# A change to a kernel

A Trainium2 kernel in raw Bass. Each change is traced through the code before it is run; then its result is given, and at the end why.

## The inputs

From the reference program:

~~~python
kernel_name = 'mk_seq_preln_d1_jaxref_r4_f6ece6'
~~~

The reference program's inputs, by name, type and shape:

~~~text
L0_attn_x: float32 [2, 2048, 256]
L0_attn_W1q: float32 [256, 256]
L0_attn_b1q: float32 [256]
L0_attn_W2q: float32 [256, 256]
L0_attn_b2q: float32 [256]
L0_attn_W1k: float32 [256, 256]
L0_attn_b1k: float32 [256]
L0_attn_W2k: float32 [256, 256]
L0_attn_b2k: float32 [256]
L0_attn_W1v: float32 [256, 256]
L0_attn_b1v: float32 [256]
L0_attn_W2v: float32 [256, 256]
L0_attn_b2v: float32 [256]
L0_attn_ln_w: float32 [256]
L0_attn_ln_b: float32 [256]
L0_ffn_tile_sigs: float32 [8, 32]
L0_ffn_W: float32 [8, 256, 256]
L0_ffn_b: float32 [8, 256]
~~~

## The kernel

This version passes the check below. Parts that the changes do not touch are left out, as marked.

~~~python
from contextlib import ExitStack
import concourse.bass as bass
from concourse import mybir
F32 = mybir.dt.float32
F32R = mybir.dt.float32r
I32 = mybir.dt.int32
ALU = mybir.AluOpType
ACT = mybir.ActivationFunctionType
AX_X = mybir.AxisListType.X
P = 128
NB = 2
T = 2048
# ... lines 13 to 15 left out
CH = GT // P
PER = T // GT
STEPS = NB * PER
LAST = STEPS - 1
NT = 8
# ... lines 21 to 43 left out
def mk_seq_kernel(nc, x, w1, w2, bias_cols, rows3, sigs2, ffn_w, ffn_b, pe, out):
# ... lines 45 to 48 left out
    with ExitStack() as ctx:
# ... lines 50 to 106 left out
        ring = [ps(f"ring{i}") for i in range(3)]
        sc_ps = ps("sc_ps")
        o_ps = [ps(f"o_ps{i}") for i in range(2)]
        s_ps = ps("s_ps")
        w_ps = ps("w_ps")
# ... lines 112 to 148 left out
        q_lo = sem("q_lo")
        eye_set = sem("eye_set")
        k_hi = sem("k_hi")
        k_lo = sem("k_lo")
# ... lines 153 to 155 left out
        ktok_hi = sem("ktok_hi")
        ktok_lo = sem("ktok_lo")
        scores = sem("scores")
        sc_mask = sem("sc_mask")
# ... lines 160 to 226 left out
        past = sb("past", [P, CLASSES * NT])
        passed = sb("passed", [P, 1])
        classes = sb("classes", [P, 1])
        column = sb("column", [P, 1], I32)
        tile_i = sb("tile_i", [1, SLOTS], I32)
        slot_i = sb("slot_i", [P, NB, NJ], I32)
        in_h32 = h32[:, :, :].rearrange("p m n -> p (m n)")
        attention = ExitStack()
        hT = attention.enter_context(nc.sbuf_tensor("hT", [P, 6, 2, GT], F32R))
        peT = hT[0:2 * DP, 4:6].rearrange("p m a n -> p (m a n)")
        attention.close()
        H_ROWS = 6 * GT // ROW
        T_ROWS = 12 * GT // ROW
        ALL_ROWS = H_ROWS + T_ROWS
        REUSED = SLOTS - ALL_ROWS
        in_hT = sb("slot_rows", [P, T_ROWS, ROW])
        def row_buf(n):
            i = n % ALL_ROWS
            if i < H_ROWS:
                return in_h32[:, i * ROW:i * ROW + ROW]
            return in_hT[:, i - H_ROWS]
        LOADS = 8
        PAIRS = (SLOTS - AMID) // 2
        assert AMID + 2 * PAIRS == SLOTS
        def t_bank(n):
            return sc_ps if n < AHEAD else ring[1]
        def pair_t(m):
            return [ring[0], sc_ps, ring[1]][m % 3]
        Y_BANKS = 5
        def pair_y(m):
            return [ring[2], w_ps, o_ps[1], s_ps, o_ps[0]][m % Y_BANKS]
        def pair_xb(m, a):
            if m % XB < 2:
                return xnT[:, m % XB].rearrange("p k n -> p (k n)")[:, a * GT:a * GT + GT]
            return xb_all[:, m % XB * 2 - 4:m % XB * 2 - 2].rearrange("p r a n -> p (r a n)")[:, a * GT:a * GT + GT]
        def pair_rows(m):
            i = (AMID + 2 * m) % ALL_ROWS
            if i + 2 <= H_ROWS:
                return in_h32[:, i * ROW:i * ROW + 2 * ROW].rearrange("p (b d) -> p b d", b=2)
# ... lines 266 to 272 stand in the diff
            return [q_eye[:, k, j:CH, 0, :], q_low[:, k, j:CH, :]]
        off_at = [0, 3 * P, 5 * P]
        sc_off = ktok[:, :, :, :].rearrange("p a c d -> p a (c d)")
        sc_bank = [sc_ps[:, 0:4 * P], ring[2][:, 0:3 * P], ring[0][:, 0:2 * P], ring[0][:, 2 * P:3 * P]]
        last_o = [o_ps[0], o_ps[1], s_ps, o_ps[0]]
        def dense_rows(e):
            return xres[LAST % XR][:, CH - DENSE + e, :]
        rconst = sem("rconst")
        tiles_in = sem("tiles_in")
        rv = sem("rv")
        rp = sem("rp")
        tile_less = sem("tile_less")
        tile_set = sem("tile_set")
        ones_set = sem("ones_set")
        wf_t = sem("wf_t")
        wf_hi = sem("wf_hi")
        wf_lo = sem("wf_lo")
        slot_in = [sem(f"slot_in{i}") for i in range(LOADS)]
        xnb_done = sem("xnb_done")
        xb_t = sem("xb_t")
        xb_hi = sem("xb_hi")
        xb_lo = sem("xb_lo")
        y_ps = sem("y_ps")
        y_done = sem("y_done")
        sent = [sem(f"sent{i}") for i in range(2)]
        dense_ps = sem("dense_ps")
        dense_done = sem("dense_done")
        dense_sent = sem("dense_sent")
        gate_dve = sem("gate_dve")
        block = ctx.enter_context(nc.Block())
        def alone(eng, gate):
            eng.sem_inc(gate, 1)
        def cols(c):
            return slice(c * P, (c + 1) * P)
        def splits_before(s, c):
            return SPLITS * (s // PER) + CH * (s % PER) + c
        def has_state(s, c):
            return s % PER > 0 or c > 0
        def tiles_turned(s):
            return min(s, 3) + max(0, min(s - 3, 1)) * 2 + max(0, s - 4)
# ... lines 313 to 381 left out
        def _(te):
# ... lines 383 to 387 left out
                                         stop=stop and k == n - 1 and i == 2, skip_group_check=check)
                return last
            def wpair(m, k, n0, n1):
                return [w_sp[:, m, a, k, n0:n1] for a in range(2)]
            def kept_busy(n):
                for i in range(n):
                    te.matmul(ring[2][:, :], warm_r[:, 0:P], warm_r[:, :], start=True, stop=True)
            def first_transposes():
                te.wait_ge(xn_half, 1)
                for k in range(KC):
                    for c in range(2):
                        te.transpose(ring[k][:, cols(c)], xn[:, c, cols(k)], ident[:, :])
                kept_busy(WARM[1])
                te.wait_ge(xn_done, 1)
                for k in range(KC):
                    for c in range(2, CH):
                        last = te.transpose(ring[k][:, cols(c)], xn[:, c, cols(k)], ident[:, :])
                    last.then_inc(fill, 1)
            def front_transposes(s):
                te.wait_ge(xn_done, s + 1)
                te.wait_ge(v_sum, 2 * s)
                for k in range(KC):
                    for c in range(CH):
                        last = te.transpose(ring[k][:, cols(c)], xn[:, c, cols(k)], ident[:, :])
                    last.then_inc(fill, 1)
            tiles = []
            def tile_number():
                n = len(tiles)
                if n < SLOTS:
                    if n == 0:
                        te.wait_ge(tiles_in, 16)
                    tiles.append(te.value_load(tile_i[0:1, n:n + 1], min_val=0, max_val=(NT - 1) * C))
            def bank_free(s, m):
                te.wait_ge(h_lo_dve, PARTS * s + m + 1)
            def front_h(s, ms, first):
                for m in ms:
                    if 4 <= s < 8:
                        tile_number()
                        tile_number()
# ... lines 427 to 433 stand in the diff
                        te.wait_ge(w_lo, m // 2)
                    for k in range(KC):
                        if m == 0:
                            te.wait_ge(xnT_lo, 2 * s + 1 + k)
                        last = mm3(ring[(2 + m) % 3][:, :], [wpair(m // 2, k, m % 2 * P, m % 2 * P + P)],
                                   [[xnT[:, a, k, :] for a in range(2)]], start=k == 0, stop=k == KC - 1)
                    last.then_inc(fill, 1)
            def rests_made(s, which):
                te.wait_ge(h_lo_dve, PARTS * s + 2 * which + 2)
            def front_qk(s, which, first):
                rests_made(s, which)
                if first:
                    te.wait_ge(w_lo, 3 + which)
                for j in (2 * which, 2 * which + 1):
                    if j < 3:
                        bank_free(s, 3 + j)
                    else:
                        te.wait_ge(q_lo, 2 * s + 1)
                    mm3(ring[(8 + j) % 3][:, :], [wpair(3 + which, k, j % 2 * P, j % 2 * P + P) for k in range(KC)],
                        [[hT[:, 2 * which + k, a, :] for a in range(2)] for k in range(KC)]).then_inc(fill, 1)
            def front_v(s, first):
                rests_made(s, 2)
                if first:
                    te.wait_ge(w_lo, 5)
                for j in range(2):
                    if j == 0:
                        te.wait_ge(q_lo, 2 * s + 2)
                    else:
                        te.wait_ge(k_lo, 2 * s + 1)
                    for c in (2 * j, 2 * j + 1):
                        last = mm3(ring[j][:, c % 2 * C:c % 2 * C + C],
# ... lines 465 to 478 stand in the diff
                    both = kept[c][:, :].rearrange("p (a n) -> p a n", a=2)
                    for k in range(KC):
                        wide = both[:, :, 0:P] if k else kept[c][:, 0:2 * P].rearrange("p (a n) -> p a n", a=2)
                        k_hi_c, k_lo_c = [kT[:, a, k, cols(c)] for a in range(2)]
                        te.matmul(wide, k_hi_c, q_eye[:, k, c], start=k == 0, stop=False, skip_group_check=True)
                        te.matmul(o, k_hi_c, q_low[:, k, c, :], start=False, stop=False, skip_group_check=True)
                        last = te.matmul(wide, k_lo_c, q_eye[:, k, c], start=False, stop=k == KC - 1,
                                         skip_group_check=True)
                    last.then_inc(scores, 1)
            def back_chunk(s, c):
                back_state(s, c)
                back_scores(s, c)
            def back_state(s, c):
                i = CH * s + c
                if i >= 2:
                    te.wait_ge(o_sq, i - 1)
                o = o_ps[c % 2][:, 0:C]
                seen = has_state(s, c)
                if seen:
                    te.wait_ge(s_lo, splits_before(s, c))
                    mm3(o, [q_chunk(k, c) for k in range(KC)],
                        [[state[:, a, k * C:k * C + C] for a in range(2)] for k in range(KC)], stop=False)
                if c == 0:
                    te.wait_ge(v_lo, 2 * s + 2)
                vs = [vtok[:, a, c, :] for a in range(2)]
                if not seen:
                    te.wait_ge(zeroed, s // PER + 1)
                if state_kept(s, c):
                    te.wait_ge(ktok_lo, CH * s + c + 1)
                    for k in range(KC):
                        last = mm3(s_ps[:, k * C:k * C + C], [[ktok[:, a, c, cols(k)] for a in range(2)]], [vs],
                                   start=False, check=True)
                    last.then_inc(s_ready, 1)
            def back_scores(s, c):
                if c == 0:
                    te.wait_ge(sc_lo, s + 1)
                mm3(o_ps[c % 2][:, 0:C], [[scT[:, a, cols(c)] for a in range(2)]],
                    [[vtok[:, a, c, :] for a in range(2)]], start=not has_state(s, c)).then_inc(o_ready, 1)
            def tile_weights(t):
                te.wait_ge(tile_set, t + 1)
                if t:
                    te.wait_ge(wf_lo, t)
                for k in range(KC):
                    for o in range(KC):
                        last = te.transpose(w_ps[:, k * C + o * P:k * C + o * P + P],
                                            tile_stage[t % 2][:, o, cols(k)], ident[:, :])
                last.then_inc(wf_t, 1)
            def route_scores():
                te.wait_ge(rv, SIGNED)
                te.wait_ge(table_in, 16)
                for j in range(NJ):
                    last = te.matmul(sc_ps[:, j * NT:j * NT + NT], peT[:, cols(j)], sgn_r[:, :],
                                     start=True, stop=True)
                last.then_inc(rp, 1)
            def route_counts():
                te.wait_ge(rv, MATCHED)
                te.wait_ge(rconst, 5)
                oh = onehot[:, :, :].rearrange("p t j -> p (t j)")
                te.matmul(sc_ps[:, 128:256], lower[:, :], oh, start=True, stop=True)
                te.matmul(sc_ps[:, 256:384], ones[:, :], oh, start=True, stop=True).then_inc(rp, 1)
            te.wait_ge(warm_set, 1)
            kept_busy(WARM[0])
            te.wait_ge(consts, 2)
            first_transposes()
            kept_busy(WARM[2])
            front_h(0, range(4), True)
            route_scores()
            front_h(0, (4, 5), True)
            front_qk(0, 0, True)
            front_qk(0, 1, True)
# ... lines 549 to 555 stand in the diff
                if i < Y_BANKS:
                    te.wait_ge(y_done, AMID + PAIRS + i - Y_BANKS + 1)
                else:
                    te.wait_ge(dense_done, 2 * (i - Y_BANKS + 1))
                mm3(pair_y(PAIRS + i)[:, :], [[pair_xb(PAIRS, a)[:, cols(2 * e + k)] for a in range(2)] for k in range(KC)],
                    [[wf[:, a, k, 2 * g * C:2 * g * C + 2 * C] for a in range(2)] for k in range(KC)]
                    ).then_inc(dense_ps, 1)
            def last_scores(j):
                if j == 0:
                    te.wait_ge(q_lo, 2 * STEPS)
                    te.wait_ge(k_lo, 2 * STEPS)
                    te.wait_ge(sc_lo, LAST)
                    te.wait_ge(xb_lo, AHEAD)
                elif j == 2:
                    te.wait_ge(v_sum, 2 * STEPS - 1)
                last = mm3(sc_bank[j].rearrange("p (c n) -> p c n", n=P),
                           [[kT[:, a, k, cols(j)] for a in range(2)] for k in range(KC)],
                           [q_from(k, j) for k in range(KC)])
                if j != 2:
                    last.then_inc(scores, 1)
            def last_state(c):
                if c == 0:
                    te.wait_ge(s_lo, splits_before(LAST, 0))
                i = CH * LAST + c
                if c < 2:
                    te.wait_ge(o_sq, i - 1)
                elif c == 3:
                    te.wait_ge(o_cen, i - 2)
                mm3(last_o[c][:, 0:C], [q_chunk(k, c) for k in range(KC)],
                    [[state[:, a, k * C:k * C + C] for a in range(2)] for k in range(KC)], stop=False)
            def last_out(c):
                if c == 0:
                    te.wait_ge(v_lo, 2 * STEPS)
                    te.wait_ge(off_lo, 3)
                    te.wait_ge(sc_lo, STEPS)
                pairs = []
                for j in range(c):
                    at = off_at[j] + (c - j - 1) * P
                    pairs.append([sc_off[:, a, at:at + P] for a in range(2)])
# ... lines 595 to 606 left out
                    te.wait_ge(xb_lo, n)
                for k in range(KC):
                    last = te.transpose(t_bank(n)[:, cols(k)], xn[:, n % CH, cols(k)], ident[:, :])
                last.then_inc(xb_t, 1)
            def slot_products(n):
                te.wait_ge(xb_lo, n + 1)
                if n == 0:
                    te.wait_ge(wf_lo, NT)
                else:
                    te.wait_ge(y_done, n)
                mm3(w_ps[:, 0:C], [[xb_all[:, n % XB, a, cols(k)] for a in range(2)] for k in range(KC)],
                    [[wf[:, a, k, bass.ds(tiles[n], C)] for a in range(2)] for k in range(KC)]).then_inc(y_ps, 1)
            def pair_transposes(m):
                te.wait_ge(xnb_done, AMID + 2 * m + 2)
                if m == 0:
                    te.wait_ge(off_lo, 3)
                    te.wait_ge(diagonal, CH - 1)
                elif m == 2:
                    te.wait_ge(xb_lo, AMID)
                elif m > 2:
                    te.wait_ge(xb_lo, AMID + m - 2)
                for i in range(4):
                    last = te.transpose(pair_t(m)[:, cols(i)], xn[:, (AMID + 2 * m + i // 2) % CH, cols(i % 2)], ident[:, :])
                last.then_inc(xb_t, 1)
            def pair_products(m):
                te.wait_ge(xb_lo, AMID + m + 1)
                if m == 0:
                    te.wait_ge(off_lo, 3)
                    te.wait_ge(diagonal, CH - 1)
                elif m == 1:
                    te.wait_ge(y_done, AMID)
                elif m < Y_BANKS:
                    te.wait_ge(o_cen, CH * STEPS)
                else:
                    te.wait_ge(y_done, AMID + m - Y_BANKS + 1)
                for h in range(2):
                    t = tiles[AMID + 2 * m + h]
                    last = mm3(pair_y(m)[:, h * C:h * C + C],
                               [[pair_xb(m, a)[:, cols(2 * h + k)] for a in range(2)] for k in range(KC)],
# ... lines 646 to 652 stand in the diff
                front_h(s + 1, (1,), False)
                back_chunk(s, 1)
                front_h(s + 1, (2, 3), False)
                if s == 3:
                    tile_weights(3)
                elif s > 3:
                    tile_weights(s + 1)
                else:
                    tile_weights(s)
                back_chunk(s, 2)
                front_h(s + 1, (4, 5), False)
                if s == 3:
                    tile_weights(4)
                back_chunk(s, 3)
# ... lines 667 to 675 stand in the diff
            back_scores(s, 0)
            front_h(LAST, (1,), False)
            slot_transposes(0)
            back_chunk(s, 1)
            front_h(LAST, (2, 3), False)
            slot_products(0)
            slot_transposes(1)
            back_chunk(s, 2)
            front_h(LAST, (4,), False)
            slot_products(1)
            slot_transposes(2)
            front_h(LAST, (5,), False)
            back_chunk(s, 3)
            slot_products(2)
            slot_transposes(3)
            front_qk(LAST, 0, False)
            slot_products(3)
            slot_transposes(4)
            front_qk(LAST, 1, False)
            slot_products(4)
            slot_transposes(5)
            front_v(LAST, False)
            slot_products(5)
            last_scores(0)
            slot_transposes(6)
            last_scores(1)
            last_scores(2)
            last_scores(3)
            last_state(0)
            last_state(1)
            slot_products(6)
            slot_transposes(7)
            last_out(0)
            last_out(1)
            last_state(2)
            slot_products(7)
            slot_transposes(8)
            last_out(2)
            last_state(3)
            slot_products(8)
            last_out(3)
            pair_transposes(0)
# ... lines 718 to 726 left out
        def _(act):
# ... lines 728 to 731 left out
            def xnT_rounded(s):
                for k in range(KC):
                    act.wait_ge(fill, FILLS * s + 1 + k)
                    nc.scalar.copy(xnT[:, 0, k, :], ring[k][:, :]).then_inc(xnT_hi, 1)
            def hidden(s, m):
                act.wait_ge(fill, FILLS * s + 3 + m)
                full = ring[(2 + m) % 3][:, :]
                nc.scalar.activation(full, ring[(2 + m) % 3][:, :], ACT.Gelu,
# ... lines 740 to 742 left out
            def q_rounded(s, j):
# ... lines 744 to 746 left out
                nc.scalar.activation(q_eye[:, j, :, 0, :], ring[(8 + j) % 3][:, :].rearrange("p (c n) -> p c n", c=CH),
                                     ACT.Identity,
                                     bias=b2c[:, Q, j:j + 1]).then_inc(q_hi, 1)
            def k_rounded(s, j):
                act.wait_ge(fill, FILLS * s + 11 + j)
                nc.scalar.activation(kT[:, 0, j, :], ring[(10 + j) % 3][:, :], ACT.Identity,
# ... lines 753 to 756 left out
            def scores_rounded(s):
                if s < LAST:
                    act.wait_ge(sc_mask, CH * s + CH)
# ... lines 760 to 762 left out
            def ktok_rounded(s, c):
                act.wait_ge(scores, CH * s + c + 1)
                nc.scalar.copy(ktok[:, 0, c, :], kept[c][:, P:P + C]).then_inc(ktok_hi, 1)
# ... lines 766 to 770 left out
                i = CH * s + c
                act.wait_ge(o_cen, i + 1)
                if s:
                    act.wait_ge(o_sq, i + 1 - CH)
                    act.wait_ge(var2, s)
                nc.scalar.activation(o_junk[:, c, :], o_ps[c % 2][:, 0:C], ACT.Square, accum_out=sq2[:, c:c + 1]
                                     ).then_inc(o_sq, 1)
            def lead_norm(s, cs):
                if cs[0] == 0:
                    act.wait_ge(shift1, s)
                    act.wait_ge(fill, FILLS * (s - 1) + 2)
                for c in cs:
                    last = nc.scalar.activation(xn[:, c, :], xt[s % 2][:, c, :], ACT.Identity, bias=sh1[:, c:c + 1],
                                                scale=rs1[:, c:c + 1])
                if cs[-1] == CH - 1:
                    last.then_inc(xn_done, 1)
            def tile_rounded(t):
                act.wait_ge(wf_t, t + 1)
                nc.scalar.copy(wf[:, 0, :, t * C:t * C + C], w_ps[:, :].rearrange("p (k n) -> p k n", k=KC)
                               ).then_inc(wf_hi, 1)
            act.wait_ge(w_in[0], 16)
            nc.scalar.copy(w_sp[:, 0, 0, :, :], w_stage[:, 0, :, :]).then_inc(w1q_hi, 1)
            xnT_rounded(0)
            act.wait_ge(cols_in, 16)
            for m in range(6):
                if m == 4:
                    act.wait_ge(rp, 1)
                hidden(0, m)
            act.wait_ge(blank_set, 2)
            act.dma_start(sorted_rows.rearrange("(n p) d -> p n d", p=P),
                          blank[:, :].unsqueeze(1).broadcast_to([P, SLOTS, ROW])).then_inc(blank_in, 16)
            q_rounded(0, 0)
            lead_norm(1, (0,))
            q_rounded(0, 1)
            lead_norm(1, (1,))
            k_rounded(0, 0)
            lead_norm(1, (2,))
            k_rounded(0, 1)
            lead_norm(1, (3,))
# ... lines 810 to 816 stand in the diff
                    act.wait_ge(slot_in[n % LOADS], 16 * (n // LOADS) + 16)
                else:
                    act.wait_ge(shift3, STEPS + 1)
                if n >= AMID + CH:
                    act.wait_ge(xb_t, AMID + (n - CH - AMID) // 2 + 1)
                elif n >= CH:
                    act.wait_ge(xb_t, n - CH + 1)
                else:
                    act.wait_ge(fill, FILLS * LAST + 2)
                r = row_buf(n) if n < SLOTS else dense_rows(n - SLOTS)
                nc.scalar.activation(xn[:, n % CH, 0:C - 1], r[:, 0:C - 1], ACT.Identity, bias=r[:, SHIFT:SHIFT + 1],
                                     scale=r[:, RSTD:RSTD + 1]).then_inc(xnb_done, 1)
            def pair_norm(m):
                slot_norm(AMID + 2 * m)
                slot_norm(AMID + 2 * m + 1)
            def pair_rounded(m):
                act.wait_ge(xb_t, AMID + m + 1)
                if m < 2:
                    act.wait_ge(fill, FILLS * LAST + 8)
                elif m < XB:
                    act.wait_ge(y_ps, AMID)
                else:
                    act.wait_ge(y_ps, AMID + m - XB + 1)
                nc.scalar.copy(pair_xb(m, 0), pair_t(m)[:, :]).then_inc(xb_hi, 1)
            def slot_rounded(n):
                act.wait_ge(xb_t, n + 1)
                if n == 0:
                    act.wait_ge(res_done, STEPS)
                if n >= XB:
                    act.wait_ge(y_ps, n - XB + 1)
                nc.scalar.copy(xb_all[:, n % XB, 0, :], t_bank(n)[:, 0:C]).then_inc(xb_hi, 1)
            def last_rounded(j):
                act.wait_ge(diagonal, j + 1)
# ... lines 850 to 856 stand in the diff
                hidden(s + 1, 1)
                out_squared(s, 0)
                state_rounded(s, 1)
                hidden(s + 1, 2)
                hidden(s + 1, 3)
                out_squared(s, 1)
                state_rounded(s, 2)
                if s == 3:
                    tile_rounded(3)
                elif s > 3:
                    tile_rounded(s + 1)
                else:
                    tile_rounded(s)
                hidden(s + 1, 4)
                lead_norm(s + 2, (0,))
                hidden(s + 1, 5)
                if s == 3:
                    tile_rounded(4)
                out_squared(s, 2)
                out_squared(s, 3)
                q_rounded(s + 1, 0)
                state_rounded(s, 3)
                q_rounded(s + 1, 1)
                lead_norm(s + 2, (1,))
                k_rounded(s + 1, 0)
                lead_norm(s + 2, (2,))
                k_rounded(s + 1, 1)
                lead_norm(s + 2, (3,))
# ... lines 885 to 894 stand in the diff
            slot_norm(0)
            tile_rounded(NT - 1)
            hidden(LAST, 1)
            out_squared(s, 0)
            slot_rounded(0)
            state_rounded(s, 1)
            slot_norm(1)
            hidden(LAST, 2)
            hidden(LAST, 3)
            out_squared(s, 1)
            slot_rounded(1)
            state_rounded(s, 2)
            slot_norm(2)
            hidden(LAST, 4)
            slot_rounded(2)
            slot_norm(3)
            hidden(LAST, 5)
            out_squared(s, 2)
            out_squared(s, 3)
            slot_rounded(3)
            slot_norm(4)
            q_rounded(LAST, 0)
            state_rounded(s, 3)
            slot_norm(5)
            q_rounded(LAST, 1)
            slot_rounded(4)
            slot_norm(6)
            k_rounded(LAST, 0)
            k_rounded(LAST, 1)
            slot_rounded(5)
            slot_norm(7)
            v_rounded(LAST, 0)
            v_rounded(LAST, 1)
            last_rounded(0)
            slot_rounded(6)
            last_rounded(1)
            slot_norm(8)
            last_rounded(2)
            slot_norm(9)
# ... lines 934 to 944 left out
        def _(dve):
# ... lines 946 to 975 left out
            def xnT_rest(s):
                for k in range(KC):
                    dve.wait_ge(xnT_hi, 2 * s + 1 + k)
                    nc.vector.tensor_tensor(xnT[:, 1, k, :], ring[k][:, :], xnT[:, 0, k, :].bitcast(F32),
                                            ALU.subtract).then_inc(xnT_lo, 1)
            def h_rest(s, m):
                dve.wait_ge(h_hi, 6 * s + m + 1)
                nc.vector.tensor_tensor(hT[:, m, 1, :], ring[(2 + m) % 3][:, :], hT[:, m, 0, :].bitcast(F32),
                                        ALU.subtract).then_inc(h_lo_dve, 1)
            def q_rest(s, js=(0, 1)):
                for j in js:
                    dve.wait_ge(q_hi, 2 * s + 1 + j)
                    nc.vector.scalar_tensor_tensor(out=q_low[:, j], in0=ring[(8 + j) % 3][:, :].rearrange("p (c n) -> p c n", c=CH),
                                                   scalar=b2c[:, Q, j:j + 1], in1=q_eye[:, j, :, 0, :].bitcast(F32),
                                                   op0=ALU.add, op1=ALU.subtract).then_inc(q_lo, 1)
            def k_rest(s, j):
                dve.wait_ge(k_hi, 2 * s + 1 + j)
                nc.vector.scalar_tensor_tensor(out=kT[:, 1, j, :], in0=ring[(10 + j) % 3][:, :],
                                               scalar=b2c[:, K, j:j + 1], in1=kT[:, 0, j, :].bitcast(F32),
                                               op0=ALU.add, op1=ALU.subtract).then_inc(k_lo, 1)
            def chunk_rest(s, c):
                dve.wait_ge(ktok_hi, CH * s + c + 1)
                nc.vector.tensor_tensor(ktok[:, 1, c, :], kept[c][:, P:P + C], ktok[:, 0, c, :].bitcast(F32),
                                        ALU.subtract).then_inc(ktok_lo, 1)
                nc.vector.tensor_tensor(sc32[:, cols(c)], kept[c][:, 0:P], tril[:, :], ALU.mult).then_inc(sc_mask, 1)
            def v_biased(s, j):
                dve.wait_ge(fill, FILLS * s + 13 + j)
                nc.vector.tensor_tensor(v32[:, 2 * j:2 * j + 2, :], ring[j][:, :].rearrange("p (c d) -> p c d", c=2),
# ... lines 1004 to 1033 left out
            def x1_final(s, cs):
                if cs[0] == 0 or s == LAST:
                    dve.wait_ge(o_cen, CH * s + (CH if s < LAST else cs[-1] + 1))
                    dve.wait_ge(rstd2, s + 1 + (s == LAST) * (cs[0] // 2))
                    dve.wait_ge(res_done, s + 1)
                for c in cs:
# ... lines 1040 to 1042 left out
            def x1_stats(s, cs):
                dve.wait_ge(x1_made, CH * s + cs[-1] + 1)
                for c in cs:
                    last = nc.vector.bn_stats(st3[:, c, :], xres[s % XR][:, c, 0:C])
                last.then_inc(stat3, 1)
            def x1_var(s, cs):
                part = s + 1 + (s == LAST) * (cs[0] // 2)
                these = slice(cs[0], cs[-1] + 1)
# ... lines 1051 to 1054 left out
                for c in cs:
# ... lines 1056 to 1061 left out
            def tile_rest(t):
                dve.wait_ge(wf_hi, t + 1)
                nc.vector.tensor_tensor(wf[:, 1, :, t * C:t * C + C], w_ps[:, :].rearrange("p (k n) -> p k n", k=KC),
                                        wf[:, 0, :, t * C:t * C + C].bitcast(F32), ALU.subtract).then_inc(wf_lo, 1)
# ... lines 1066 to 1081 left out
            def route_argmax():
                dve.wait_ge(rp, 1)
                dve.wait_ge(rconst, 6)
                link(nc.vector.tensor_copy(rsc[:, :, :], sc_ps[:, 0:NJ * NT].rearrange("p (j t) -> p t j", t=NT)))
# ... lines 1086 to 1090 left out
            def route_ranks():
                dve.wait_ge(rp, 2)
                link(nc.vector.tensor_copy(ranks[:, :, :, :].rearrange("p a t j -> p (a t j)"), sc_ps[:, 128:384]))
# ... lines 1094 to 1160 left out
            dve.wait_ge(w1q_hi, 1)
            nc.vector.tensor_tensor(w_sp[:, 0, 1, :, :], w_stage[:, 0, :, :], w_sp[:, 0, 0, :, :].bitcast(F32),
                                    ALU.subtract).then_inc(w1q_lo, 1)
            xnT_rest(0)
            route_signs()
            dve.wait_ge(w_in[3], 16)
            nc.vector.tensor_scalar(w_stage[:, 3, :, :], w_stage[:, 3, :, :], INV_SCALE, None,
                                    ALU.mult).then_inc(w_scaled, 1)
            dve.wait_ge(w_in[5], 16)
            nc.vector.tensor_reduce(w_mean[:, :], w_stage[:, 5, :, :], AX_X, ALU.add).then_inc(w_even, 1)
            dve.wait_ge(w_even, 1)
            nc.vector.tensor_scalar(w_mean[:, :], w_mean[:, :], -1.0 / C, None, ALU.mult).then_inc(w_even, 1)
            dve.wait_ge(w_even, 2)
            nc.vector.tensor_tensor(w_stage[:, 5, :, :], w_stage[:, 5, :, :],
                                    w_mean[:, :].unsqueeze(2).broadcast_to([P, KC, C]), ALU.add).then_inc(w_even, 1)
            for m in range(3):
                h_rest(0, m)
            dve.wait_ge(cols_in, 16)
            nc.vector.tensor_scalar(b2c[:, Q, :], b2c[:, Q, :], INV_SCALE, None, ALU.mult).then_inc(w_scaled, 1)
            h_rest(0, 3)
            lead_stat(1)
            h_rest(0, 4)
            lead_var(1)
            h_rest(0, 5)
            dve.wait_ge(w_scaled, 2)
            q_rest(0, (0,))
            dve.wait_ge(w_lo, 3)
            dve.wait_ge(rows_in_place, 16)
            route_argmax()
            q_rest(0, (1,))
            k_rest(0, 0)
            nc.vector.tensor_reduce(b_mean[:, :], b2v_row[:, :], AX_X, ALU.add).then_inc(b_even, 1)
            dve.wait_ge(b_even, 1)
            nc.vector.tensor_scalar(b_mean[:, :], b_mean[:, :], -1.0 / C, None, ALU.mult).then_inc(b_even, 1)
            dve.wait_ge(b_even, 2)
            nc.vector.tensor_scalar(b2v_row[:, :], b2v_row[:, :], b_mean[:, 0:1], None, ALU.add).then_inc(b_even, 1)
            k_rest(0, 1)
            dve.wait_ge(b_even, 3)
            route_ranks()
# ... lines 1200 to 1208 stand in the diff
            def slot_rest(n):
                dve.wait_ge(xb_hi, n + 1)
                nc.vector.tensor_tensor(xb_all[:, n % XB, 1, :], t_bank(n)[:, 0:C],
                                        xb_all[:, n % XB, 0, :].bitcast(F32), ALU.subtract).then_inc(xb_lo, 1)
            def slot_out(n):
                dve.wait_ge(y_ps, n + 1)
                r = row_buf(n)[:, 0:C]
                nc.vector.tensor_tensor(r, w_ps[:, 0:C], r, ALU.add).then_inc(y_done, 1)
            def pair_rest(m):
                dve.wait_ge(xb_hi, AMID + m + 1)
                nc.vector.tensor_tensor(pair_xb(m, 1), pair_t(m)[:, :], pair_xb(m, 0).bitcast(F32),
                                        ALU.subtract).then_inc(xb_lo, 1)
            def pair_out(m):
                dve.wait_ge(y_ps, AMID + m + 1)
                y = pair_y(m)[:, :].rearrange("p (b c) -> p b c", b=2)
                r = pair_rows(m)
                if r is not None:
                    last = nc.vector.tensor_tensor(r[:, :, 0:C], y, r[:, :, 0:C], ALU.add)
                else:
                    for h in range(2):
                        r = row_buf(AMID + 2 * m + h)[:, 0:C]
                        last = nc.vector.tensor_tensor(r, y[:, h, :], r, ALU.add)
                last.then_inc(y_done, 1)
            def dense_out(e, t):
                i = NT // 2 * e + t // 2
                dve.wait_ge(dense_ps, i + 1)
                if t:
                    dve.wait_ge(dense_done, NT * e + t)
                j = NJ - DENSE + e
                nc.vector.scalar_tensor_tensor(out=dense_rows(e)[:, 0:C], in0=pair_y(PAIRS + i)[:, t % 2 * C:t % 2 * C + C],
                                               scalar=onehot[:, t, j:j + 1], in1=dense_rows(e)[:, 0:C],
                                               op0=ALU.mult, op1=ALU.add).then_inc(dense_done, 1)
            def last_masked(j):
                dve.wait_ge(scores, CH * LAST + min(j, 2) + 1)
                made = nc.vector.tensor_tensor(sc32[:, cols(j)], sc_bank[j][:, 0:P], tril[:, :], ALU.mult)
                if j != 2:
                    made.then_inc(diagonal, 1)
            def last_v_rest(j):
                dve.wait_ge(v_hi, 2 * LAST + 1 + j)
# ... lines 1248 to 1254 left out
            for s in range(LAST - 1):
# ... lines 1256 to 1258 left out
                h_rest(s + 1, 1)
                if s:
                    x1_var(s - 1, range(CH))
                state_rest(s, 1)
                out_centred(s, 1)
                if s == 0:
                    route_blocks()
                elif s == 1:
                    route_chosen()
                lead_stat(s + 2)
                h_rest(s + 1, 2)
                lead_var(s + 2)
                h_rest(s + 1, 3)
                state_rest(s, 2)
                out_centred(s, 2)
                if s == 3:
                    tile_rest(3)
                elif s > 3:
                    tile_rest(s + 1)
                else:
                    tile_rest(s)
                if s == 0:
                    route_order()
                elif s == 1:
                    route_slots()
                elif s == 2:
                    route_tables()
                h_rest(s + 1, 4)
                h_rest(s + 1, 5)
                out_centred(s, 3)
                if s == 3:
                    tile_rest(4)
                q_rest(s + 1, (0,))
                state_rest(s, 3)
                q_rest(s + 1, (1,))
                x1_final(s, (0,))
                k_rest(s + 1, 0)
                x1_final(s, (1,))
                k_rest(s + 1, 1)
# ... lines 1298 to 1306 stand in the diff
                out_centred(s + 1, 0)
            s = LAST - 1
            dve.wait_ge(fill, FILLS * LAST + 2)
            nc.vector.memset(xn[:, :, C - 1:C], 1.0).then_inc(ones_set, 1)
            h_rest(LAST, 0)
            x1_stats(s - 1, range(CH))
            tile_rest(NT - 1)
            h_rest(LAST, 1)
            x1_var(s - 1, range(CH))
            slot_rest(0)
            state_rest(s, 1)
            out_centred(s, 1)
            h_rest(LAST, 2)
            h_rest(LAST, 3)
            slot_out(0)
            slot_rest(1)
            state_rest(s, 2)
            out_centred(s, 2)
            h_rest(LAST, 4)
            slot_out(1)
            slot_rest(2)
            h_rest(LAST, 5)
            out_centred(s, 3)
            slot_out(2)
            slot_rest(3)
            q_rest(LAST)
            slot_out(3)
            slot_rest(4)
            x1_final(s, range(CH))
            k_rest(LAST, 0)
            x1_stats(s, range(CH))
            k_rest(LAST, 1)
            x1_var(s, range(CH))
            state_rest(s, 3)
            slot_out(4)
            slot_rest(5)
            v_biased(LAST, 0)
            v_biased(LAST, 1)
            slot_out(5)
# ... lines 1346 to 1385 left out
        def _(pool):
# ... lines 1387 to 1421 left out
            def rstd_out(s, cs=range(CH)):
                part, these = s + 1, slice(cs[0], cs[-1] + 1)
# ... lines 1424 to 1426 left out
                else:
                    part = s + 1 + cs[0] // 2
                    pool.wait_ge(o_aggr, cs[-1] + 1)
# ... lines 1430 to 1432 left out
            def rstd_x1(s, cs=range(CH)):
                part, these = s + 1 + (s == LAST) * (cs[0] // 2), slice(cs[0], cs[-1] + 1)
# ... lines 1435 to 1444 left out
            def rows_sorted(s, cs):
                pool.wait_ge(shift3, s + 1 + (s == LAST) * (cs[0] // 2))
                for c in cs:
# ... lines 1448 to 1484 left out
            nc.gpsimd.tensor_copy(q_eye[:, :, :, 1, :].rearrange("p k c n -> p (k c) n"),
                                  ident[:, :].unsqueeze(1).broadcast_to([P, KC * CH, P])).then_inc(eye_set, 1)
# ... lines 1487 to 1586 left out
~~~

## The check

Each version is built for the chip and then run in the instruction-level simulator with its race detector on. The run must end, and the outputs must be finite and agree with the reference within bounds. A version can fail by a data race, a semaphore race, a deadlock, NaN or inf, wrong values, a read of memory that it has not written, or a refusal by the build. The simulator fills memory that was never written with NaN and refuses most reads of bytes that still belong to an earlier tile. The race detector takes semaphore waits and drains, with what follows from them, as order. Queue order serves between TensorE's matmuls and transposes, except in the row-tile case below; on another engine it does not order a compute instruction's write after an earlier compute instruction's read, whatever the distance. It also counts as data races, when nothing orders them, two engines on one PSUM bank and 32-partition quadrant, reads included; two matmuls from different row tiles of one tiling mode into one bank and quadrant; and two Pool instructions in which different Q7 cores both read or both write the same 16 partitions, the cores being counted from each operand's start partition. A wait on an engine's compute instruction covers its earlier compute instructions. Most reads of SBUF or PSUM bytes last written under another tensor's name are refused, padding included.

## Change 1, to the kernel above

~~~diff
--- before.py
+++ after.py
@@ -266,7 +266,7 @@
             if i >= H_ROWS and i + 2 <= ALL_ROWS:
                 return in_hT[:, i - H_ROWS:i - H_ROWS + 2, :]
             return None
-        kept = [sc_ps, w_ps, ring[2], sc_ps]
+        kept = [sc_ps, ring[2], w_ps, sc_ps]
         def q_chunk(k, c):
             return [q_eye[:, k, c, 0, :], q_low[:, k, c, :]]
         def q_from(k, j):
@@ -427,7 +427,7 @@
                     if m >= 3:
                         bank_free(s, m - 3)
                     elif m == 0 and s:
-                        te.wait_ge(sc_mask, CH * s - 1)
+                        te.wait_ge(sc_mask, CH * s - 2)
                     if first and m == 0:
                         te.wait_ge(w1q_lo, 1)
                     elif first and m % 2 == 0:
@@ -465,14 +465,15 @@
                                    [[hT[:, 4 + k, a, cols(c)] for a in range(2)] for k in range(KC)],
                                    [wpair(5, k, 0, C) for k in range(KC)])
                     last.then_inc(fill, 1)
-            def front_scores(s):
-                te.wait_ge(q_lo, 2 * s + 2)
-                te.wait_ge(k_lo, 2 * s + 2)
-                if s == 0:
-                    te.wait_ge(eye_set, 1)
-                else:
-                    te.wait_ge(wf_lo, tiles_turned(s))
-                for c in range(CH):
+            def front_scores(s, cs):
+                if cs[0] == 0:
+                    te.wait_ge(q_lo, 2 * s + 2)
+                    te.wait_ge(k_lo, 2 * s + 2)
+                    if s == 0:
+                        te.wait_ge(eye_set, 1)
+                for c in cs:
+                    if c == 2 and s:
+                        te.wait_ge(wf_lo, tiles_turned(s))
                     if c == CH - 1:
                         te.wait_ge(sc_mask, CH * s + 1)
                     o = kept[c][:, 0:P]
@@ -549,7 +550,9 @@
             route_counts()
             front_v(0, True)
             te.wait_ge(rv, MATCHED + 1)
-            front_scores(0)
+            front_scores(0, (0, 1))
+            front_transposes(1)
+            front_scores(0, (2, 3))
             def dense_products(e, g):
                 i = NT // 2 * e + g
                 te.wait_ge(xb_lo, AMID + PAIRS + 1)
@@ -646,7 +649,6 @@
                                [[wf[:, a, k, bass.ds(t, C)] for a in range(2)] for k in range(KC)])
                 last.then_inc(y_ps, 1)
             for s in range(LAST - 1):
-                front_transposes(s + 1)
                 back_state(s, 0)
                 front_h(s + 1, (0,), False)
                 back_scores(s, 0)
@@ -667,9 +669,10 @@
                 front_qk(s + 1, 0, False)
                 front_qk(s + 1, 1, False)
                 front_v(s + 1, False)
-                front_scores(s + 1)
+                front_scores(s + 1, (0, 1))
+                front_transposes(s + 2)
+                front_scores(s + 1, (2, 3))
             s = LAST - 1
-            front_transposes(LAST)
             back_state(s, 0)
             front_h(LAST, (0,), False)
             tile_weights(NT - 1)
@@ -810,7 +813,9 @@
             v_rounded(0, 0)
             ktok_rounded(0, 0)
             v_rounded(0, 1)
-            for c in range(1, CH):
+            ktok_rounded(0, 1)
+            xnT_rounded(1)
+            for c in (2, 3):
                 ktok_rounded(0, c)
             def slot_norm(n):
                 if n < SLOTS:
@@ -850,7 +855,6 @@
                 w = (CH - 1 - j) * P
                 nc.scalar.copy(sc_off[:, 0, off_at[j]:off_at[j] + w], sc_bank[j][:, P:P + w]).then_inc(off_hi, 1)
             for s in range(LAST - 1):
-                xnT_rounded(s + 1)
                 scores_rounded(s)
                 state_rounded(s, 0)
                 hidden(s + 1, 0)
@@ -885,10 +889,11 @@
                 v_rounded(s + 1, 0)
                 ktok_rounded(s + 1, 0)
                 v_rounded(s + 1, 1)
-                for c in range(1, CH):
+                ktok_rounded(s + 1, 1)
+                xnT_rounded(s + 2)
+                for c in (2, 3):
                     ktok_rounded(s + 1, c)
             s = LAST - 1
-            xnT_rounded(LAST)
             scores_rounded(s)
             state_rounded(s, 0)
             hidden(LAST, 0)
@@ -1200,9 +1205,11 @@
             v_biased(0, 0)
             v_biased(0, 1)
             dve.wait_ge(consts, 4)
-            for c in range(CH):
+            for c in (0, 1):
                 chunk_rest(0, c)
             xnT_rest(1)
+            for c in (2, 3):
+                chunk_rest(0, c)
             scores_rest(0)
             state_rest(0, 0)
             out_centred(0, 0)
@@ -1298,9 +1305,11 @@
                 v_biased(s + 1, 0)
                 x1_final(s, (2,))
                 v_biased(s + 1, 1)
-                for c in range(CH):
+                for c in (0, 1):
                     chunk_rest(s + 1, c)
                 xnT_rest(s + 2)
+                for c in (2, 3):
+                    chunk_rest(s + 1, c)
                 scores_rest(s + 1)
                 state_rest(s + 1, 0)
                 x1_final(s, (3,))
~~~

### Trace

1. The hunks, in order.
 - `kept`: chunk 1 moves to `ring[2]`, chunk 2 to `w_ps`; chunks 0 and 3 stay on `sc_ps`.
 - `front_h`, m == 0: the wait becomes `sc_mask >= CH*s - 2`.
 - `front_scores(s, cs)`: split in two; the `wf_lo` wait moves to c == 2.
 - TensorE prologue, loop and tail: `front_transposes` of the following step moves between the halves (banks `ring[0]`, `ring[1]`, semaphore `fill`).
 - ScalarE: `xnT_rounded` moves between `ktok_rounded` 1 and 2.
 - VectorE: `xnT_rest` moves between `chunk_rest` 1 and 2.

2. Constants. T is 2048. The loop runs s = 0..5. The `fill` indices run 1, 2 (transposes), 3..8 (h), 9..12 (q, k), 13, 14 (v). Transposes of step s+2 follow `front_v(s+1)` with no other fill producer between, so the numbering is unchanged.

3. Does chunk 1 find `ring[2]` free? The last writer before it is `front_qk` j = 3, bank `(8+3)%3 = 2`. Its readers are `k_rounded` and `k_rest(s, 1)`. `front_scores` waits `k_lo >= 2*s + 2` at cs[0] == 0, and the subtract waits `k_hi`, so both reads are done. Free.

4. Who writes `ring[2]` next? `front_h(s', m=0)` uses bank `(2+0)%3 = 2`. Chunk 1 of step s'-1 makes `sc_mask` equal CH*(s'-1)+2 = CH*s'-2. For s' = 1 that is 2, for s' = 4 it is 14, for s' = 7 it is 26. The increment sits on the second VectorE read of the bank, and `chunk_rest` waits `ktok_hi`, which covers ScalarE's read. The new constant is exact for the new map.

5. Does chunk 2 find `w_ps` free? At s = 0 no printed earlier use of `w_ps` exists; `route_scores` and `route_counts` use `sc_ps`. For s >= 1, c == 2 waits `wf_lo >= tiles_turned(s)`: s = 1 gives 1 (tile 0 turned in iteration 0); s = 4 gives 3 + 2 = 5 (iteration 3 turns tiles 3 and 4); s = 6 gives 3 + 2 + 2 = 7 (iteration 5 turns tile 6). `tile_rest` reads the bank after `wf_hi`, so `wf_lo` covers both readers. The VectorE stream does `tile_rest` before the chunks, so the wait can be met.

6. Is `w_ps` released before the next `tile_weights`? In the loop, `tile_weights` follows `back_scores(s, 0)`, which waits `sc_lo >= s + 1`; `scores_rest(s)` stands after all four `chunk_rest` calls on VectorE. The tail differs: `back_state(6, 0)`, `front_h(LAST, (0,))`, `tile_weights(NT - 1)`, and only then `back_scores`. There `front_h` now waits `sc_mask >= 26`, while chunk 2 of step 6 needs 27. The `xnT_lo` waits do not help, since `xnT_rest(7)` now precedes `chunk_rest(6, 2)`. This looks like an unordered write into a bank still being read.

7. Test of that suspicion with `back_state(6, 0)`. `has_state(6, 0)` is true because 6 % 4 = 2, so TensorE waits `s_lo >= splits_before(6, 0)` = SPLITS + 8. Batch 2 starts at step 4 with no state for chunk (4,0). Splits are needed for (4,1..3), three, for (5,0..3), four, and for (6,0), one: eight. `state_rest(s, c)` stands before `out_centred(s, c)` on VectorE, and chunk (0,1) needs count 1, so the eighth split is `state_rest(6, 0)`. Its body is left out, but the count and its place agree. VectorE issues it after `chunk_rest(6, 2)`, `chunk_rest(6, 3)` and `scores_rest(6)`, and a wait on an engine's compute instruction covers its earlier compute instructions. The transposes of tile 7 are therefore behind both VectorE reads of `w_ps`, and through `ktok_hi` behind ScalarE's read. The suspicion closes on the `s_lo` wait, not on `sc_mask`.

8. `sc_ps`: chunk 3 keeps `sc_mask >= CH*s + 1`. Chunk 0 of step s+1 follows `back_scores(s, 0)` with `sc_lo >= s + 1`, hence after chunk 3 of step s was read. At s = 0 the `rv >= MATCHED + 1` wait still precedes it.

9. `ring[0]` and `ring[1]` taken early by the transposes: the last users are `front_v` j = 0, 1, read by `v_biased`. `front_transposes(s)` waits `v_sum >= 2*s`; for s = 1 that is 2, both halves of step 0. After it, chunks 2 and 3 use `w_ps` and `sc_ps`, and `back_state` uses `o_ps` and `s_ps`. `front_h` m = 1 returns to `ring[0]` after m = 0 has waited `xnT_lo` for both k. No overlap. The Trainium skill page on PSUM says two engines on one bank and quadrant collide, reads included; each handover above has a semaphore.

10. `xnT` overwritten earlier: `xnT_rounded(s+2)` waits `fill` of transposes issued after `front_h(s+1)`'s last matmul on TensorE. The TensorE page states that matmuls complete in program order, so every read of `xnT` is over. `xnT_rest` follows through `xnT_hi`.

11. Can the new order stall? TensorE after chunks 0, 1 needs `xn_done >= s + 3`, made by `lead_norm(s+2, (3,))`, which ScalarE issues before `v_rounded(s+1, 0)`; in the prologue `lead_norm(1, (3,))` precedes `v_rounded(0, 0)`. Its own start waits `fill >= FILLS*(s+1) + 2`, already produced one half-step earlier. ScalarE then does ktok 1, xnT, ktok 2, 3, matching TensorE's production order, and VectorE does chunks 0, 1, xnT, chunks 2, 3. Chunk 3 on TensorE needs only chunk 0's mask. `front_scores(s+1, (2, 3))` needs `wf_lo` from earlier VectorE work. No cycle.

12. Coverage of steps: transposes run for 1 in the prologue and s+2 = 2..7 in the loop, once each; `xnT_rounded` and `xnT_rest` likewise. `front_scores` covers 0..6, and the last step uses `last_scores`. All new operands keep their shapes and read fp32 PSUM.

13. Weighing. No fault remains on the printed lines. The riskiest access is `tile_weights(NT - 1)` writing `w_ps` after chunk 2 of step 6, closed by `te.wait_ge(s_lo, splits_before(s, c))` in `back_state`; the residual doubt is the unprinted `state_rest`. The forecast is that the version passes.

Verdict before the run: it passes the check (chance of passing: 85 in 100).

### Result

The version failed with a data race.

~~~text
PsumBankConflict: PSUM bank conflict (core 0): PE WRITE(w_ps) and the earlier Activation READ(w_ps) both use PSUM bank 7, partitions 0-31, and nothing orders them: the earlier instruction is Activation instruction #262 and engine PE is only synchronized with Activation instructions through #261.
Prior Instruction I-4109 : ACT TensorCopy wait:S[scores]>=27 out=[dt.float32r@ktok_set+512:[[2048, 128], [1, 256]]] in=[dt.float32@w_ps_set+128:[[512, 128], [1, 256]]]  update:S[ktok_hi]++1
Current Instruction I-2034 :  PE Matmult wait:S[wf_lo]>=7 out=[dt.float32@w_ps_set:[[512, 128], [1, 128]]] in=[dt.float32@ident_set:[[128, 128], [1, 128]], dt.float32@w_stage_set+2560:[[3072, 128], [1, 128]]] start_tensor_calc=True stop_tensor_calc=True is_transpose=True tile_size=(128, 128) tile_position=(0, 0) 
~~~

## Trying a fix

Steps 6 and 7 named this access, but step 7 closed it wrongly. `scores>=27` is chunk 2 of step 6, `wf_lo>=7` is `tile_weights(NT - 1)`. `splits_before(0, 1)` is 1, likely from `state_rest(0, 0)`; the last of eight splits is then `state_rest(5, 3)`, before the chunks. A wait for mask 27 is needed.

~~~diff
--- before.py
+++ after.py
@@ -676,4 +676,5 @@
             back_state(s, 0)
             front_h(LAST, (0,), False)
+            te.wait_ge(sc_mask, CH * LAST - 1)
             tile_weights(NT - 1)
             back_scores(s, 0)
~~~

Count 27 of `sc_mask` is the second VectorE read of `w_ps` for chunk 2 of step 6, behind the `ktok_hi` wait on ScalarE's read, so all three reads are ordered. The chunk's matmuls are already issued, so no cycle arises. In the loop, `back_scores(s, 0)` stands before every `tile_weights`. What remains is a second race in lines left out, hidden by the first; the other printed handovers hold, which makes a pass likely. Chance of passing: 92 in 100.

The patched version passed the check.

The run confirms that the wait for mask 27 orders the tail's transposes behind the reads of `w_ps`; it was not run on a chip. The patch cures the fault and keeps all of the change. It gives up only a start of tile 7's transposes before chunk 2's mask. Calling `tile_weights(NT - 1)` after `back_scores(s, 0)` would also order them. The owner of the eighth split rests on the left-out body of `state_rest`.

## Why change 1 failed

The rule that decides is the checker's: two engines on one bank and quadrant need an order between them, reads included. Before the change, chunk 1 held `w_ps` and `front_h(LAST, (0,))` waited for `CH * s - 1`, which covered it. A chip can be harmed: by the Trainium skill's PSUM page, a TensorE write overlapping a ScalarE read raises an error and can spoil data. Not run on a chip.

The trace in hindsight. Step 6 found the fault, with `sc_lo` coming too late in the tail. Step 7 then closed it wrongly: "the eighth split is `state_rest(6, 0)`". The count of eight is right, the owner is not.

Step 7 said that `state_rest(s, c)` stands before `out_centred(s, c)` on VectorE and took it to make the state that chunk c needs. For c = 3 the printed VectorE order is the reverse: `out_centred(s, 3)`, then `state_rest(s, 3)`. If `state_rest(s, 3)` made the state that chunk 3 needs, `back_state(s, 3)` would wait on `s_lo` behind an `out_centred` that needs its output, a likely deadlock in the passing kernel.

So `state_rest(s, c)` likely splits the state after chunk c, and the `s_lo` wait covers nothing of chunk (6, 2), which agrees with the message. Step 9's closing clause, "each handover above has a semaphore", and step 13 repeat the error. The patched version supplies the missing order with one wait in the tail.

To carry over. When a PSUM bank is given to a later chunk and a wait count is lowered, check every other writer of that bank in the tail as well as the loop. Before letting a semaphore close a race, identify which instruction makes the awaited increment by testing its place against all printed calls.
